# Second attention block: value projection moved to plain float32, with a kept float32 transposed activation and a repacked staged weight layout

A Trainium2 kernel in raw Bass, reviewed for correctness before it was run.

## The reference

~~~python
import numpy as np
import jax
import jax.numpy as jnp
def _softmax(x, axis=-1):
    return jax.nn.softmax(x, axis=axis)
def _gelu(x):
    return jax.nn.gelu(x, approximate=True)
def _silu(x):
    return jax.nn.silu(x)
def _sigmoid(x):
    return jax.nn.sigmoid(x)
def _layernorm(x, axis=-1, eps=1e-05):
    m = jnp.mean(x, axis=axis, keepdims=True)
    v = jnp.var(x, axis=axis, keepdims=True)
    return (x - m) / jnp.sqrt(v + eps)
def _scatter_add(tgt, idx, src, axis=0):
    return tgt.at[idx].add(src)
def _segment_sum(src, seg, n):
    return jax.ops.segment_sum(src, seg, n)
kernel_name = 'mk_hybrid_d1_jaxref_r8_b0eea7'
def setup_inputs(seed: int=0):
    np.random.seed(seed)
    _w = jnp.asarray
    def _L0_attn_a_setup():
        import jax, jax.numpy as jnp
        import numpy as np
        B, S, D = (4, 512, 128)
        GROUP = 32
        HEAD = 128
        INNER = 256
        key = jax.random.key(seed)
        ks = jax.random.split(key, 16)
        s = 0.02
        return {'x': jax.random.normal(ks[0], (B, S, D), jnp.float32), 'Wv': jax.random.normal(ks[1], (D, INNER), jnp.float32) * s, 'bv': jnp.zeros((INNER,), jnp.float32), 'Wg': jax.random.normal(ks[2], (D, INNER), jnp.float32) * s, 'bg': jnp.zeros((INNER,), jnp.float32), 'Win': jax.random.normal(ks[3], (D, HEAD), jnp.float32) * s, 'bin_': jnp.zeros((HEAD,), jnp.float32), 'Wout': jax.random.normal(ks[4], (INNER, D), jnp.float32) * s, 'bout': jnp.zeros((D,), jnp.float32), 'g_qq': 1.0 + jax.random.normal(ks[5], (HEAD,), jnp.float32) * s, 'b_qq': jnp.zeros((HEAD,), jnp.float32), 'g_qk': 1.0 + jax.random.normal(ks[6], (HEAD,), jnp.float32) * s, 'b_qk': jnp.zeros((HEAD,), jnp.float32), 'g_lq': 1.0 + jax.random.normal(ks[7], (HEAD,), jnp.float32) * s, 'b_lq': jnp.zeros((HEAD,), jnp.float32), 'g_lk': 1.0 + jax.random.normal(ks[8], (HEAD,), jnp.float32) * s, 'b_lk': jnp.zeros((HEAD,), jnp.float32)}
    _L0_attn_a_in = _L0_attn_a_setup()
    def _L0_attn_b_setup():
        import jax, jax.numpy as jnp
        import numpy as np
        B, S, D = (2, 256, 128)
        H, P = (16, 64)
        NUM_OUT = 128
        key = jax.random.key(seed)
        ks = jax.random.split(key, 9)
        sc = 0.05
        return {'x': jax.random.normal(ks[0], (B, S, D), jnp.float32), 'q_w': jax.random.normal(ks[1], (H, P, D), jnp.float32) * sc, 'q_b': jax.random.normal(ks[2], (H, 1, P), jnp.float32) * sc, 'k_w': jax.random.normal(ks[3], (H, P, D), jnp.float32) * sc, 'k_b': jax.random.normal(ks[4], (H, 1, P), jnp.float32) * sc, 'v_w': jax.random.normal(ks[5], (H, P, D), jnp.float32) * sc, 'v_b': jax.random.normal(ks[6], (H, 1, P), jnp.float32) * sc, 'l_w': jax.random.normal(ks[7], (NUM_OUT, P * H), jnp.float32) * sc, 'l_b': jax.random.normal(ks[8], (1, NUM_OUT), jnp.float32) * sc}
    _L0_attn_b_in = _L0_attn_b_setup()
    def _L0_ffn_setup():
        import jax, jax.numpy as jnp
        import numpy as np
        K = 2
        CAP_FACTOR = 1.25
        key = jax.random.key(seed)
        ks = jax.random.split(key, 6)
        B, T, C, H, E = (8, 256, 128, 512, 8)
        return {'x': jax.random.normal(ks[0], (B, T, C), dtype=jnp.float32), 'Wr': jax.random.normal(ks[1], (C, E), dtype=jnp.float32) * 0.02, 'W1': jax.random.normal(ks[2], (E, C, H), dtype=jnp.float32) * 0.02, 'b1': jax.random.normal(ks[3], (E, H), dtype=jnp.float32) * 0.02, 'W2': jax.random.normal(ks[4], (E, H, C), dtype=jnp.float32) * 0.02, 'b2': jax.random.normal(ks[5], (E, C), dtype=jnp.float32) * 0.02}
    _L0_ffn_in = _L0_ffn_setup()
    _d = {'L0_attn_a_x': _L0_attn_a_in['x'], 'L0_attn_a_Wv': _L0_attn_a_in['Wv'], 'L0_attn_a_bv': _L0_attn_a_in['bv'], 'L0_attn_a_Wg': _L0_attn_a_in['Wg'], 'L0_attn_a_bg': _L0_attn_a_in['bg'], 'L0_attn_a_Win': _L0_attn_a_in['Win'], 'L0_attn_a_bin_': _L0_attn_a_in['bin_'], 'L0_attn_a_Wout': _L0_attn_a_in['Wout'], 'L0_attn_a_bout': _L0_attn_a_in['bout'], 'L0_attn_a_g_qq': _L0_attn_a_in['g_qq'], 'L0_attn_a_b_qq': _L0_attn_a_in['b_qq'], 'L0_attn_a_g_qk': _L0_attn_a_in['g_qk'], 'L0_attn_a_b_qk': _L0_attn_a_in['b_qk'], 'L0_attn_a_g_lq': _L0_attn_a_in['g_lq'], 'L0_attn_a_b_lq': _L0_attn_a_in['b_lq'], 'L0_attn_a_g_lk': _L0_attn_a_in['g_lk'], 'L0_attn_a_b_lk': _L0_attn_a_in['b_lk'], 'L0_attn_b_q_w': _L0_attn_b_in['q_w'], 'L0_attn_b_q_b': _L0_attn_b_in['q_b'], 'L0_attn_b_k_w': _L0_attn_b_in['k_w'], 'L0_attn_b_k_b': _L0_attn_b_in['k_b'], 'L0_attn_b_v_w': _L0_attn_b_in['v_w'], 'L0_attn_b_v_b': _L0_attn_b_in['v_b'], 'L0_attn_b_l_w': _L0_attn_b_in['l_w'], 'L0_attn_b_l_b': _L0_attn_b_in['l_b'], 'L0_ffn_Wr': _L0_ffn_in['Wr'], 'L0_ffn_W1': _L0_ffn_in['W1'], 'L0_ffn_b1': _L0_ffn_in['b1'], 'L0_ffn_W2': _L0_ffn_in['W2'], 'L0_ffn_b2': _L0_ffn_in['b2']}
    _x0 = _d['L0_attn_a_x']
    _d['L0_attn_a_x'] = jax.random.normal(jax.random.fold_in(jax.random.key(seed), 1), (4, 1024, 128), dtype=_x0.dtype)
    del _x0
    return _d
def reference(L0_attn_a_x, L0_attn_a_Wv, L0_attn_a_bv, L0_attn_a_Wg, L0_attn_a_bg, L0_attn_a_Win, L0_attn_a_bin_, L0_attn_a_Wout, L0_attn_a_bout, L0_attn_a_g_qq, L0_attn_a_b_qq, L0_attn_a_g_qk, L0_attn_a_b_qk, L0_attn_a_g_lq, L0_attn_a_b_lq, L0_attn_a_g_lk, L0_attn_a_b_lk, L0_attn_b_q_w, L0_attn_b_q_b, L0_attn_b_k_w, L0_attn_b_k_b, L0_attn_b_v_w, L0_attn_b_v_b, L0_attn_b_l_w, L0_attn_b_l_b, L0_ffn_Wr, L0_ffn_W1, L0_ffn_b1, L0_ffn_W2, L0_ffn_b2):
    def _L0_attn_a_ref(x, Wv, bv, Wg, bg, Win, bin_, Wout, bout, g_qq, b_qq, g_qk, b_qk, g_lq, b_lq, g_lk, b_lk):
        import jax, jax.numpy as jnp
        import numpy as np
        B, S, D = (4, 512, 128)
        GROUP = 32
        HEAD = 128
        INNER = 256
        b, s, d = x.shape
        g = s // GROUP
        xc = x.reshape(b, g, GROUP, d)
        v = jax.nn.silu(xc @ Wv + bv)
        gate = jax.nn.silu(xc @ Wg + bg)
        x_ = jax.nn.silu(xc @ Win + bin_)
        quad_q = x_ * g_qq + b_qq
        quad_k = x_ * g_qk + b_qk
        lin_q = x_ * g_lq + b_lq
        lin_k = x_ * g_lk + b_lk
        scale = jnp.asarray(INNER ** 0.5, x.dtype)
        attn = jnp.einsum('bgns,bgms->bgnm', quad_q, quad_k) / scale
        causal_mask = jnp.triu(jnp.ones((GROUP, GROUP), bool), 1)
        attn = jnp.where(causal_mask, 0.0, attn)
        attn = jnp.square(jax.nn.relu(attn))
        v_quad = jnp.einsum('bgnm,bgme->bgne', attn, v)
        kv = jnp.einsum('bgcs,bgce->bgse', lin_k, v)
        kv = jnp.cumsum(kv, axis=1) - kv
        v_lin = jnp.einsum('bgcs,bgse->bgce', lin_q, kv)
        o = (v_quad + v_lin) * gate
        o = o @ Wout + bout
        return o.reshape(b, s, d)
    def _L0_attn_b_ref(x, q_w, q_b, k_w, k_b, v_w, v_b, l_w, l_b):
        import jax, jax.numpy as jnp
        import numpy as np
        B, S, D = (2, 256, 128)
        H, P = (16, 64)
        NUM_OUT = 128
        q = jnp.einsum('bsd,hpd->bhsp', x, q_w) + q_b
        k = jnp.einsum('bsd,hpd->bhsp', x, k_w) + k_b
        v = jnp.einsum('bsd,hpd->bhsp', x, v_w) + v_b
        scores = jnp.einsum('bhqp,bhkp->bhqk', q, k) / jnp.sqrt(jnp.float32(P))
        attn = jax.nn.softmax(scores, axis=2)
        ctx = jnp.einsum('bhqk,bhkp->bqhp', attn, v)
        concat = ctx.reshape(ctx.shape[0], ctx.shape[1], H * P)
        out = concat @ l_w.T + l_b
        return out
    def _L0_ffn_ref(x, Wr, W1, b1, W2, b2):
        import jax, jax.numpy as jnp
        import numpy as np
        K = 2
        CAP_FACTOR = 1.25
        B, T, C = x.shape
        E = Wr.shape[1]
        capacity = int(T / E * CAP_FACTOR)
        probs = jax.nn.softmax(x @ Wr, axis=-1)
        topk_probs, topk_experts = jax.lax.top_k(probs, K)
        S = T * K
        e_flat = topk_experts.reshape(B, S)
        p_flat = topk_probs.reshape(B, S)
        x_rep = jnp.repeat(x, K, axis=1)
        onehot = jax.nn.one_hot(e_flat, E, dtype=jnp.int32)
        pos_all = jnp.cumsum(onehot, axis=1) - onehot
        pos = jnp.take_along_axis(pos_all, e_flat[..., None], axis=-1)[..., 0]
        keep = pos < capacity
        pos_c = jnp.minimum(pos, capacity - 1)
        b_idx = jnp.broadcast_to(jnp.arange(B)[:, None], (B, S))
        buf = jnp.zeros((E, B, capacity, C), dtype=x.dtype)
        buf = buf.at[e_flat, b_idx, pos_c].add(x_rep * keep[..., None].astype(x.dtype))
        h = jax.nn.relu(jnp.einsum('ebnc,ech->ebnh', buf, W1) + b1[:, None, None, :])
        y = jnp.einsum('ebnh,ehc->ebnc', h, W2) + b2[:, None, None, :]
        y_tok = y[e_flat, b_idx, pos_c]
        y_tok = y_tok * keep[..., None].astype(x.dtype) * p_flat[..., None]
        out = y_tok.reshape(B, T, K, C).sum(axis=2)
        return out
    x = L0_attn_a_x
    x = x + _L0_attn_a_ref(_layernorm(x, axis=-1), L0_attn_a_Wv, L0_attn_a_bv, L0_attn_a_Wg, L0_attn_a_bg, L0_attn_a_Win, L0_attn_a_bin_, L0_attn_a_Wout, L0_attn_a_bout, L0_attn_a_g_qq, L0_attn_a_b_qq, L0_attn_a_g_qk, L0_attn_a_b_qk, L0_attn_a_g_lq, L0_attn_a_b_lq, L0_attn_a_g_lk, L0_attn_a_b_lk)
    x = x + _L0_ffn_ref(_layernorm(x, axis=-1), L0_ffn_Wr, L0_ffn_W1, L0_ffn_b1, L0_ffn_W2, L0_ffn_b2)
    x = x + _L0_attn_b_ref(_layernorm(x, axis=-1), L0_attn_b_q_w, L0_attn_b_q_b, L0_attn_b_k_w, L0_attn_b_k_b, L0_attn_b_v_w, L0_attn_b_v_b, L0_attn_b_l_w, L0_attn_b_l_b)
    x = x + _L0_ffn_ref(_layernorm(x, axis=-1), L0_ffn_Wr, L0_ffn_W1, L0_ffn_b1, L0_ffn_W2, L0_ffn_b2)
    return x
_drawn_inputs = setup_inputs
def setup_inputs(seed=0):
    import zlib
    import numpy as np
    out = dict(_drawn_inputs(seed))
    spreads = {'L0_attn_a_bv': (0.0, 0.1),
     'L0_attn_a_bg': (0.0, 0.1),
     'L0_attn_a_bin_': (0.0, 0.1),
     'L0_attn_a_bout': (0.0, 0.1),
     'L0_attn_a_b_qq': (0.0, 0.1),
     'L0_attn_a_b_qk': (0.0, 0.1),
     'L0_attn_a_b_lq': (0.0, 0.1),
     'L0_attn_a_b_lk': (0.0, 0.1)}
    factors = {}
    for name, (base, spread) in spreads.items():
        noise = np.random.default_rng([zlib.crc32(name.encode()), seed]).standard_normal(out[name].shape)
        drawn = base * np.exp(spread * noise) if base else spread * noise
        out[name] = jnp.asarray(drawn.astype(out[name].dtype))
    for name, factor in factors.items():
        out[name] = (out[name] * factor).astype(out[name].dtype)
    return out
~~~

## The kernel before

This version passed the check below.

Parts that the change does not touch are left out, as marked.

~~~python
from contextlib import ExitStack
import concourse.bass as bass
from concourse import mybir
F32 = mybir.dt.float32
F32R = mybir.dt.float32r
BF16 = mybir.dt.bfloat16
U32 = mybir.dt.uint32
I32 = mybir.dt.int32
ALU = mybir.AluOpType
ACT = mybir.ActivationFunctionType
X_AXIS = mybir.AxisListType.X
P = 128
B = 4
S = 1024
T = S // P
HALF = 512
GROUP = 32
INNER = 256
EH = INNER // P
E = 8
CAP = int(S / E * 1.25)
HID = 512
HC = HID // P
SLOTS = E * CAP
ST = SLOTS // P
HEADS = 16
HD = 64
PAIRS = HEADS // 2
EPS = 1e-5
NEWTON = 3
SKIPPED = float(4 * B * SLOTS)
WQ, WK, WV, LO, BQ, BK, BV, WCOLS = 0, P, 2 * P, 3 * P, 6 * P, 6 * P + 1, 6 * P + 2, 7 * P + 2
def bass_hybrid(nc, x, wv, bv, wg, win, wout, bout, cols_a, wr, w1, b1, w2, b2, wqkv, bqk, bvv, wl, bl, out):
    with ExitStack() as keep:
        def sb(name, shape, dt=F32, stack=keep):
            return stack.enter_context(nc.sbuf_tensor(name, shape, dt))
        def sem(name):
            return keep.enter_context(nc.semaphore(name))
        bank = keep.enter_context(nc.psum_tensor("bank", [P, 8, HALF], F32))
        xres = sb("xres", [P, B * T, P])
        xhat = sb("xhat", [P, T, P])
        xhat_r = sb("xhat_r", [P, T, P])
        xT_hi = sb("xT_hi", [P, S], F32R)
        xT_lo = sb("xT_lo", [P, S], F32R)
        xT_r = sb("xT_r", [P, S])
        ident = sb("ident", [P, P])
        stats = sb("stats", [P, 2 * T, 6])
        meanvar = sb("meanvar", [P, 2 * T, 2])
        rstd = sb("rstd", [P, 2 * T])
        half_var = sb("half_var", [P, 2 * T])
        varp = sb("varp", [P, 2 * T])
        newton = sb("newton", [P, 2 * T])
        magic = sb("magic", [P, 2 * T], I32)
        w1_sb = sb("w1_sb", [P, E, HID])
        w2_sb = sb("w2_sb", [P, E, HC, P])
# ... lines 56 to 65 left out
        xslots = nc.dram_tensor("xslots", [B * SLOTS, P], F32, kind="Internal").ap()
        wpairs = nc.dram_tensor("wpairs", [PAIRS * P, WCOLS], F32, kind="Internal").ap()
        yslots = nc.dram_tensor("yslots", [B * SLOTS, P], F32, kind="Internal").ap()
# ... lines 69 to 71 left out
        load_f = sem("load_f")
        load_w = [sem("load_w0"), sem("load_w1")]
        a_split = sem("a_split")
        w_split = sem("w_split")
        w_stored = sem("w_stored")
        consts = sem("consts")
        pool_step = sem("pool_step")
        dve_step = sem("dve_step")
        zeroed = sem("zeroed")
        ln_xhat = sem("ln_xhat")
        ln_tr = sem("ln_tr")
        ln_xT = sem("ln_xT")
        ln_lo = sem("ln_lo")
        a_xproj, a_gproj, a_vproj, a_lktr = sem("a_xproj"), sem("a_gproj"), sem("a_vproj"), sem("a_lktr")
        a_sq, a_sl, a_kv, a_o, a_out = sem("a_sq"), sem("a_sl"), sem("a_kv"), sem("a_o"), sem("a_out")
        a_xs, a_gs, a_v, a_lkt, a_usq = sem("a_xs"), sem("a_gs"), sem("a_v"), sem("a_lkt"), sem("a_usq")
        a_feat, a_vbias, a_u, a_at = sem("a_feat"), sem("a_vbias"), sem("a_u"), sem("a_at")
        a_state, a_gated, a_res = sem("a_state"), sem("a_gated"), sem("a_res")
        f_lg, f_pos, f_str, f_h, f_y, f_ytr = (sem(n) for n in ("f_lg", "f_pos", "f_str", "f_h", "f_y", "f_ytr"))
        f_sub, f_exp, f_m, f_idx = sem("f_sub"), sem("f_exp"), sem("f_m"), sem("f_idx")
        f_xs, f_ha, f_hd, f_ya, f_ys = (sem(n) for n in ("f_xs", "f_ha", "f_hd", "f_ya", "f_ys"))
        f_sc, f_ld, f_st, f_ga, f_comb = (sem(n) for n in ("f_sc", "f_ld", "f_st", "f_ga", "f_comb"))
        c_stage = [sem("c_stage0"), sem("c_stage1")]
        c_proj, c_hi, c_pev, c_dup = (sem(n) for n in ("c_proj", "c_hi", "c_pev", "c_dup"))
        c_qk, c_max, c_exp, c_vs, c_av = (sem(n) for n in ("c_qk", "c_max", "c_exp", "c_vs", "c_av"))
# ... lines 97 to 102 left out
        class Steps:
            def __init__(self, engine, s):
                self.engine, self.sem, self.n = engine, s, 0
            def wait(self):
                self.engine.wait_ge(self.sem, self.n)
            def done(self, ins):
                self.n = self.n + 1
                ins.then_inc(self.sem, 1)
            def then(self, ins):
                self.done(ins)
                self.wait()
        per_row = {
            ln_xhat: T, ln_tr: T, ln_xT: 2, ln_lo: 2,
            a_xproj: 2, a_gproj: 4, a_vproj: T, a_lktr: T, a_sq: T, a_sl: T, a_kv: T - 1, a_o: 2 * T, a_out: T,
            a_xs: 2, a_gs: 4, a_v: 4, a_lkt: 2, a_usq: 2, a_feat: 4, a_vbias: 4, a_u: 2, a_at: 2, a_state: T - 1,
            a_gated: 4, a_res: 2,
            f_lg: 1, f_pos: 1, f_str: ST, f_h: 2 * E, f_y: E, f_ytr: ST, f_sub: 1, f_exp: 1, f_m: 1, f_idx: 1,
            f_xs: 3, f_ha: E, f_hd: E, f_ya: E, f_ys: 3, f_ld: 16, f_st: 16, f_comb: 2 * T,
            c_stage[0]: 8 * PAIRS, c_stage[1]: 8 * PAIRS, c_proj: 6 * PAIRS, c_hi: 8 * PAIRS, c_pev: 6 * PAIRS, c_dup: 32 * PAIRS,
            c_qk: 2 * T * PAIRS, c_max: 2 * T * PAIRS, c_exp: 2 * T * PAIRS, c_vs: T * PAIRS, c_av: T * PAIRS,
            c_ctx: 2 * PAIRS, c_out: 2 * PAIRS, c_res: 2 * PAIRS,
        }
        LN_ROUTE, LN_MAIN = 0, 5
        def norms_vector(v, step, norms, m=None):
            def row_tile(b, t):
                return xres[:, bass.ds(b * T + t, 1), :].rearrange("p a c -> p (a c)")
# ... lines 129 to 136 left out
            y, z = rstd[:, 0:w], newton[:, 0:w]
            step.then(nc.vector.tensor_scalar(varp[:, 0:w], meanvar[:, 0:w, 1], EPS, None, ALU.add))
            step.done(nc.vector.tensor_scalar(half_var[:, 0:w], varp[:, 0:w], -0.5, None, ALU.mult))
            step.then(nc.vector.tensor_scalar(z.bitcast(I32), varp[:, 0:w].bitcast(I32), 1, None, ALU.arith_shift_right))
            step.then(nc.vector.tensor_tensor(y.bitcast(I32), magic[:, 0:w], z.bitcast(I32), ALU.subtract))
            for _ in range(NEWTON):
                step.then(nc.vector.tensor_tensor(z, y, y, ALU.mult))
                step.then(nc.vector.tensor_tensor(z, z, half_var[:, 0:w], ALU.mult))
                step.then(nc.vector.scalar_tensor_tensor(out=y, in0=z, scalar=1.5, in1=y, op0=ALU.add, op1=ALU.mult))
            if m is not None:
                hold(v, f_ld, 16 * m)
            for i, (n, b, xh) in enumerate(norms):
                if not (isinstance(n, int) and n == 1):
                    v.wait_ge(ln_tr, (n - 1) * T)
                for t in range(T):
                    c = i * T + t
                    nc.vector.tensor_scalar(xh[:, t, :], row_tile(b, t), meanvar[:, c, 0:1], rstd[:, c:c + 1],
                                            ALU.subtract, ALU.mult).then_inc(ln_xhat, 1)
        def bias_vector(v, step, n, b, bias):
            xb = xres[:, bass.ds(b * T, T), :]
            v.wait_ge(ln_xhat, (n + 1) * T)
            step.done(nc.vector.tensor_tensor(xb, xb, bias[:].unsqueeze(1).to_broadcast([P, T, P]), ALU.add))
        def xT_lo_vector(v, n):
            for h in range(2):
                v.wait_ge(ln_xT, 2 * n + h + 1)
                c = slice(h * HALF, (h + 1) * HALF)
                nc.vector.tensor_tensor(xT_lo[:, c], bank[:, LN_MAIN + h, :], xT_hi[:, c].bitcast(F32),
                                        ALU.subtract).then_inc(ln_lo, 1)
        def ln_tensor(pe, n, xh, bk):
            for t in range(T):
                pe.wait_ge(ln_xhat, n * T + t + 1)
                nc.tensor.transpose(bank[:, bk + t // 4, (t % 4) * P:(t % 4 + 1) * P], xh[:, t, :], ident[:]).then_inc(ln_tr, 1)
        def ln_scalar(a, n, dst, bk):
            for h in range(2):
                a.wait_ge(ln_tr, n * T + 4 * (h + 1))
                nc.scalar.activation(dst[:, h * HALF:(h + 1) * HALF], bank[:, bk + h, :], ACT.Copy).then_inc(ln_xT, 1)
        def cols(i, n=P):
            return slice(i * n, (i + 1) * n)
        stage_f = keep
        def small(name, dt=F32):
# ... lines 177 to 196 left out
        TR = [(2, 0, 4), (3, 4, 8), (4, 8, ST)]
        def over_e(t):
            return t.unsqueeze(2).to_broadcast([P, T, E])
        def logits_tensor(pe, m, n):
            pe.wait_ge(ln_xT, 2 * n + 2)
            for t in range(T):
                ins = nc.tensor.matmul(bank[:, 0, t * E:(t + 1) * E], xT_r[:, cols(t)], wr_sb[:], start=True, stop=True)
# ... lines 204 to 212 left out
        def experts_tensor(pe, m, beside):
            pe.wait_ge(f_ld, 16 * (m + 1))
            for bk, lo, hi in TR:
                for i in range(lo, hi):
                    nc.tensor.transpose(bank[:, bk, cols(i - lo)], slots_sb[:, i, :], ident[:]).then_inc(f_str, 1)
            pe.wait_ge(f_xs, 3 * (m + 1))
            def up(e):
# ... lines 220 to 240 left out
            pe.wait_ge(f_ya, E * (m + 1))
            for bk, lo, hi in TR:
                for i in range(lo, hi):
                    nc.tensor.transpose(bank[:, bk, cols(i - lo)], yT[:, cols(i)], ident[:]).then_inc(f_ytr, 1)
        def behind_tensor(pe, m, n, with_experts):
            def beside(e):
# ... lines 247 to 254 left out
            else:
                for e in (3, 4, 7):
                    beside(e)
            ln_tensor(pe, n + 1, xhat, LN_MAIN)
        def last_behind_tensor(pe, m, n):
            def beside(e):
# ... lines 261 to 267 left out
            nc.scalar.activation(ex[:], lg[:], ACT.Exp).then_inc(f_exp, 1)
        def behind_scalar(a, m, n, with_experts):
            def beside(e):
                if e == 3:
                    ln_scalar(a, n, xT_r, LN_ROUTE)
                if e == 5:
                    probs_scalar(a, m)
            if with_experts:
                experts_scalar(a, m - 1, beside)
            else:
                for e in (3, 5):
                    beside(e)
            ln_scalar(a, n + 1, xT_hi, LN_MAIN)
        def last_behind_scalar(a, m, n):
            ln_scalar(a, n, xT_r, LN_ROUTE)
            probs_scalar(a, m)
            experts_scalar(a, m - 1, lambda e: None)
        def experts_scalar(a, m, beside):
            for bk, lo, hi in TR:
                a.wait_ge(f_str, ST * m + hi)
                nc.scalar.activation(xsT[:, lo * P:hi * P], bank[:, bk, 0:(hi - lo) * P], ACT.Copy).then_inc(f_xs, 1)
            def hidden(e):
                if e >= 2:
                    a.wait_ge(f_y, E * m + e - 1)
                for c in range(HC):
# ... lines 293 to 306 left out
            answer(E - 1)
            for bk, lo, hi in TR:
                a.wait_ge(f_ytr, ST * m + hi)
                nc.scalar.activation(slots_sb[:, lo:hi, :], bank[:, bk, 0:(hi - lo) * P].rearrange("p (t c) -> p t c", c=P),
                                     ACT.Copy).then_inc(f_ys, 1)
        def route_vector(v, step, m, b):
            v.wait_ge(f_lg, m + 1)
            logits = bank[:, 0, 0:T * E].rearrange("p (t e) -> p t e", e=E)
            step.then(nc.vector.tensor_reduce(nmax[:], logits, X_AXIS, ALU.max))
            nc.vector.tensor_tensor(lg[:], logits, over_e(nmax[:]), ALU.subtract).then_inc(f_sub, 1)
            v.wait_ge(f_exp, m + 1)
            step.then(nc.vector.tensor_reduce(rsum[:], ex[:], X_AXIS, ALU.add))
# ... lines 319 to 333 left out
            pos = bank[:, 1, 0:T * E].rearrange("p (t e) -> p t e", e=E)
            step.done(nc.vector.tensor_scalar(keepmat[:], pos, float(CAP), None, ALU.is_lt))
            step.then(nc.vector.tensor_scalar(tmp[:], pos, float(CAP - 1), None, ALU.min))
            step.then(nc.vector.tensor_tensor(rowmat[:], tmp[:],
                                              rowbase[:, bass.ds(b, 1), :].to_broadcast([P, T, E]), ALU.add))
# ... lines 339 to 348 left out
        ROUTE_STEPS = 4 + 5 + 1 + 5 + 3 + 4 + 3
        def norm_steps(rows):
            return rows * T + 5 + 3 * NEWTON
        def combine_tiles(v, step, m, b, k, tiles):
            if k == 0 and tiles[0] == 0:
                step.then(nc.vector.tensor_copy(wtok[:].rearrange("p k t -> p (k t)"),
                                                wtok_ring[:, bass.ds(b, 1), :].rearrange("p a c -> p (a c)")))
                hold(v, f_ga, 256 * m)
            if k == 1 and tiles[0] == 0:
                hold(v, f_comb, 2 * T * m + T)
            for t in tiles:
# ... lines 360 to 366 left out
        def scatter(p, m):
            hold(p, f_idx, m + 1)
            for k in range(2):
                for t in range(T):
                    nc.gpsimd.indirect_dma_start(out=xslots[:, :], out_offset=bass.IndirectOffsetOnAxis(ap=row_s[:, k, t:t + 1], axis=0),
                                                 in_=xhat_r[:, t, :], in_offset=None,
                                                 bounds_check=B * SLOTS - 1, oob_is_err=False).then_inc(f_sc, 16)
        def gather(p, step, m, b):
# ... lines 375 to 378 left out
            for k in range(2):
                for t in range(T):
                    nc.gpsimd.indirect_dma_start(out=yg[:, k, t, :], out_offset=None, in_=yslots[:, :],
                                                 in_offset=bass.IndirectOffsetOnAxis(ap=row_g[:, k, t:t + 1], axis=0),
                                                 bounds_check=B * SLOTS - 1, oob_is_err=False).then_inc(f_ga, 16)
        def load_slots(sp, m, b):
            hold(sp, f_st, 16 * m)
            hold(sp, f_sc, 256 * m)
            sp.dma_start(slots_sb[:], xslots[bass.ds(b * SLOTS, SLOTS), :].rearrange("(i p) c -> p i c", p=P)).then_inc(f_ld, 16)
        def store_slots(sp, m, b):
            hold(sp, f_ys, 3 * (m + 1))
            sp.dma_start(yslots[bass.ds(b * SLOTS, SLOTS), :].rearrange("(i p) c -> p i c", p=P), slots_sb[:]).then_inc(f_st, 16)
        stage_a = ExitStack()
        wa_sb = sb("wa_sb", [P, P + 2 * INNER], stack=stage_a)
        wa_hi, wa_lo = (sb(n, [P, P + 2 * INNER], F32R, stack=stage_a) for n in ("wa_hi", "wa_lo"))
        WG, WVA = P, P + INNER
        w_raw = [sb(f"w_raw{i}", [P, 3 * P], stack=stage_a) for i in range(2)]
        w_parts = [sb(f"w_parts{i}", [P, WCOLS], F32R, stack=stage_a) for i in range(2)]
        wout_sb = sb("wout_sb", [P, EH, P], stack=stage_a)
        bv_sb = sb("bv_sb", [P, INNER], stack=stage_a)
        ca = sb("ca", [P, 11], stack=stage_a)
        m_quad = sb("m_quad", [P, P], stack=stage_a)
        m_lin = sb("m_lin", [P, P], stack=stage_a)
        base = sb("base", [P, S], stack=stage_a)
        qqT, qkT, lqT, lkT = (sb(n, [P, S], stack=stage_a) for n in ("qqT", "qkT", "lqT", "lkT"))
        gateT = sb("gateT", [P, EH, S], stack=stage_a)
        vact = sb("vact", [P, T, INNER], stack=stage_a)
        lk = sb("lk", [P, T, P], stack=stage_a)
        relu_m = sb("relu_m", [P, S], stack=stage_a)
        attnT = sb("attnT", [P, S], stack=stage_a)
        state = sb("state", [P, T, INNER], stack=stage_a)
        KV_BANK = [2, 2, 3, 3, 4, 4, 5]
        def a_tensor(pe, r, n):
            if not (isinstance(r, int) and r <= 2):
                pe.wait_ge(f_ys, 3 * (r - 1))
            for h in range(2):
                pe.wait_ge(ln_xT, 2 * n + h + 1)
                x_hi, x_lo, o = xT_hi[:, cols(h, HALF)], xT_lo[:, cols(h, HALF)], bank[:, 2 + h, :]
                nc.tensor.matmul(o, wa_hi[:, 0:P], x_hi, start=True, stop=False)
                nc.tensor.matmul(o, wa_lo[:, 0:P], x_hi, start=False, stop=False)
                pe.wait_ge(ln_lo, n + h + 2)
                nc.tensor.matmul(o, wa_hi[:, 0:P], x_lo, start=False, stop=True).then_inc(a_xproj, 1)
            for e in range(EH):
                c = slice(WG + e * P, WG + (e + 1) * P)
                for h in range(2):
                    x_hi, x_lo, o = xT_hi[:, cols(h, HALF)], xT_lo[:, cols(h, HALF)], bank[:, 4 + 2 * e + h, :]
                    nc.tensor.matmul(o, wa_hi[:, c], x_hi, start=True, stop=False)
                    nc.tensor.matmul(o, wa_lo[:, c], x_hi, start=False, stop=False)
                    nc.tensor.matmul(o, wa_hi[:, c], x_lo, start=False, stop=True).then_inc(a_gproj, 1)
            pe.wait_ge(f_idx, r)
            for t in range(T):
                if t == 4:
                    pe.wait_ge(a_xs, 2 * r + 2)
                x_hi, x_lo, o = xT_hi[:, cols(t)], xT_lo[:, cols(t)], bank[:, t // 2, cols(t % 2, INNER)]
                nc.tensor.matmul(o, x_hi, wa_hi[:, WVA:], start=True, stop=False)
                nc.tensor.matmul(o, x_hi, wa_lo[:, WVA:], start=False, stop=False)
                nc.tensor.matmul(o, x_lo, wa_hi[:, WVA:], start=False, stop=True).then_inc(a_vproj, 1)
            pe.wait_ge(a_gs, 4 * r + 2)
            pe.wait_ge(a_feat, 4 * r + 1)
# ... lines 438 to 471 left out
        def a_scalar(a, r):
            for h in range(2):
                a.wait_ge(a_xproj, 2 * r + h + 1)
                nc.scalar.activation(base[:, cols(h, HALF)], bank[:, 2 + h, :], ACT.Silu, bias=ca[:, 2:3]).then_inc(a_xs, 1)
            for e in range(EH):
                for h in range(2):
                    a.wait_ge(a_gproj, 4 * r + 2 * e + h + 1)
                    nc.scalar.activation(gateT[:, e, cols(h, HALF)], bank[:, 4 + 2 * e + h, :], ACT.Silu,
                                         bias=ca[:, e:e + 1]).then_inc(a_gs, 1)
            for k in range(4):
                a.wait_ge(a_vbias, 4 * r + k + 1)
                nc.scalar.activation(vact[:, 2 * k:2 * k + 2, :], vact[:, 2 * k:2 * k + 2, :], ACT.Silu).then_inc(a_v, 1)
            for h in range(2):
                a.wait_ge(a_lktr, T * r + 4 * (h + 1))
                nc.scalar.activation(lk[:, 4 * h:4 * h + 4, :], bank[:, 4 + h, :].rearrange("p (t c) -> p t c", c=P),
                                     ACT.Copy).then_inc(a_lkt, 1)
            for h in range(2):
                a.wait_ge(a_u, 2 * r + h + 1)
                nc.scalar.activation(relu_m[:, cols(h, HALF)], relu_m[:, cols(h, HALF)], ACT.Square).then_inc(a_usq, 1)
        def split_vector(v, step, b):
            for i in range(2):
                v.wait_ge(load_w[i], 48 * (b + 1))
                hi, lo = w_parts[i][:, 0:LO], w_parts[i][:, LO:2 * LO]
                bq = w_parts[i][:, BQ:BQ + 1].bitcast(F32)
                step.done(nc.vector.tensor_scalar(w_raw[i][:, WQ:WQ + P], w_raw[i][:, WQ:WQ + P], HD ** -0.5, None, ALU.mult))
                step.then(nc.vector.tensor_scalar(bq, bq, HD ** -0.5, None, ALU.mult))
                step.then(nc.vector.tensor_copy(hi, w_raw[i][:]))
                nc.vector.tensor_tensor(lo, w_raw[i][:], hi.bitcast(F32), ALU.subtract).then_inc(w_split, 1)
        def split_loads(sp, b):
            for i in range(2):
                biases, pair = w_parts[i][:, BQ:].bitcast(F32), 2 * b + i
                sp.dma_start(w_raw[i][:], wqkv[:, pair, :]).then_inc(load_w[i], 16)
                sp.dma_start(biases[:, 0:2], bqk[:, pair, :]).then_inc(load_w[i], 16)
                sp.dma_start(biases[:, 2:], bvv[pair, :].partition_broadcast(P)).then_inc(load_w[i], 16)
        def split_stores(sp, b):
            for i in range(2):
                pair = 2 * b + i
                sp.wait_ge(w_split, pair + 1)
                sp.dma_start(wpairs[pair * P:(pair + 1) * P, :], w_parts[i][:].bitcast(F32)).then_inc(w_stored, 16)
        def a_vector(v, step, r, n, b):
            xT_lo_vector(v, n)
            bias_vector(v, step, n, b, bout_sb)
            split_vector(v, step, b)
            v.wait_ge(a_xs, 2 * r + 2)
# ... lines 516 to 521 left out
            for h in range(2):
                v.wait_ge(a_sq, T * r + 4 * (h + 1))
                nc.vector.scalar_tensor_tensor(
                    out=relu_m[:, cols(h, HALF)].rearrange("p (t c) -> p t c", c=P),
                    in0=bank[:, 6 + h, :].rearrange("p (t c) -> p t c", c=P), scalar=0.0,
                    in1=m_quad[:].unsqueeze(1).to_broadcast([P, 4, P]), op0=ALU.max, op1=ALU.mult).then_inc(a_u, 1)
            for h in range(2):
                v.wait_ge(a_sl, T * r + 4 * (h + 1))
                step.done(nc.vector.tensor_tensor(
                    attnT[:, cols(h, HALF)].rearrange("p (t c) -> p t c", c=P),
                    bank[:, h, :].rearrange("p (t c) -> p t c", c=P),
                    m_lin[:].unsqueeze(1).to_broadcast([P, 4, P]), ALU.mult))
            step.wait()
            for h in range(2):
                v.wait_ge(a_usq, 2 * r + h + 1)
                nc.vector.tensor_tensor(attnT[:, cols(h, HALF)], relu_m[:, cols(h, HALF)], attnT[:, cols(h, HALF)],
                                        ALU.add).then_inc(a_at, 1)
            for t in range(1, T):
# ... lines 540 to 546 left out
            for e in range(EH):
                for h in range(2):
                    v.wait_ge(a_o, 2 * T * r + T * e + 4 * (h + 1))
                    nc.vector.tensor_tensor(gateT[:, e, cols(h, HALF)], bank[:, (6 if e == 0 else 0) + h, :],
                                            gateT[:, e, cols(h, HALF)], ALU.mult).then_inc(a_gated, 1)
            for h in range(2):
                v.wait_ge(a_out, T * r + 4 * (h + 1))
                xr = xres[:, bass.ds(b * T + 4 * h, 4), :]
                nc.vector.tensor_tensor(xr, bank[:, 2 + h, :].rearrange("p (t c) -> p t c", c=P), xr, ALU.add).then_inc(a_res, 1)
            hold(v, a_res, 2 * r + 2)
        stage_a.close()
        stage_c = ExitStack()
        ws = [sb(f"ws{i}", [P, WCOLS], F32R, stack=stage_c) for i in range(2)]
        qst = [[sb(f"q{i}{h}", [P, 2, S], F32R, stack=stage_c) for h in range(2)] for i in range(2)]
        kst = [[sb(f"k{i}{h}", [P, S], F32R, stack=stage_c) for h in range(2)] for i in range(2)]
# ... lines 562 to 567 left out
        ctxT = sb("ctxT", [P, S], stack=stage_c)
        SC = [(0, 1), (2, 3)]
        CX = (4, 5)
        PJ = (6, 7)
        FIRST_PJ = (7, 2, 3, 4, 6, 5)
        SPAN = 2 * T
        def rows(h):
            return slice(h * HD, (h + 1) * HD)
        def project(pe, par, pi, k, bk, n=None):
            w = ws[par]
            if k == 0:
                pe.wait_ge(c_stage[par], 8 * (pi - par + 2))
            if k < 4:
                c, x_hi, x_lo = WQ if k < 2 else WK, xT_hi[:, cols(k % 2, HALF)], xT_lo[:, cols(k % 2, HALF)]
                nc.tensor.matmul(bank[:, bk, :], w[:, c:c + P], x_hi, start=True, stop=False)
                nc.tensor.matmul(bank[:, bk, :], w[:, LO + c:LO + c + P], x_hi, start=False, stop=False)
                if n is not None and k < 2:
                    pe.wait_ge(ln_lo, n + k + 2)
                ins = nc.tensor.matmul(bank[:, bk, :], w[:, c:c + P], x_lo, start=False, stop=True)
            else:
                for t in range(4):
                    x_hi, x_lo = xT_hi[:, cols(4 * (k - 4) + t)], xT_lo[:, cols(4 * (k - 4) + t)]
                    nc.tensor.matmul(bank[:, bk, cols(t)], x_hi, w[:, WV:WV + P], start=True, stop=False)
                    nc.tensor.matmul(bank[:, bk, cols(t)], x_hi, w[:, LO + WV:LO + WV + P], start=False, stop=False)
                    ins = nc.tensor.matmul(bank[:, bk, cols(t)], x_lo, w[:, WV:WV + P], start=False, stop=True)
            ins.then_inc(c_proj, 1)
        def out_tensor(pe, pi, pair_row, n, last):
            if n == 0:
                pe.wait_ge(c_ctx, 2 * (pi + 1))
            if last:
                pe.wait_ge(c_res, 2 * pi - 1 + n)
            else:
                pe.wait_ge(c_pev, 6 * (pi + 3) - 1 + n)
            for t in range(4):
                ins = nc.tensor.matmul(bank[:, PJ[n], cols(t)], ctxT[:, cols(4 * n + t)],
                                       wl_sb[:, bass.ds(pair_row, 1), :].rearrange("p a c -> p (a c)"), start=True, stop=True)
            ins.then_inc(c_out, 1)
        def out_vector(v, pi, b, n):
# ... lines 606 to 609 left out
            nc.vector.tensor_tensor(xr, bank[:, PJ[n], :].rearrange("p (t c) -> p t c", c=P), xr, ALU.add).then_inc(c_res, 1)
        def proj_hi(a, par, pr_i, k, bk):
            w = ws[par]
            a.wait_ge(c_proj, 6 * pr_i + k + 1)
            for h in range(2):
                r = rows(h)
                dst = qst[par][h][r, 0, cols(k % 2, HALF)] if k < 2 else kst[par][h][r, cols(k % 2, HALF)]
                bias = (w[r, BQ:BQ + 1] if k < 2 else w[r, BK:BK + 1]).bitcast(F32)
                nc.scalar.activation(dst, bank[r, bk, :], ACT.Identity, bias=bias).then_inc(c_hi, 1)
        def proj_lo(v, par, pr_i, k, bk):
            w = ws[par]
            if k >= 4:
                v.wait_ge(c_proj, 6 * pr_i + k + 1)
                nc.vector.tensor_tensor(vst[par][:, 4 * (k - 4):4 * (k - 3), :],
                                        bank[:, bk, :].rearrange("p (t c) -> p t c", c=P),
                                        w[:, BV:BV + P].bitcast(F32).unsqueeze(1).to_broadcast([P, 4, P]), ALU.add).then_inc(c_pev, 1)
                return
            for h in range(2):
                r, o = rows(h), rows(1 - h)
                v.wait_ge(c_hi, 8 * pr_i + 2 * k + h + 1)
                if k < 2:
                    hi, lo = qst[par][h][r, 0, cols(k, HALF)], qst[par][h][r, 1, cols(k, HALF)]
                    bias = w[r, BQ:BQ + 1].bitcast(F32)
                else:
                    hi, lo = kst[par][h][r, cols(k - 2, HALF)], kst[par][h][o, cols(k - 2, HALF)]
                    bias = w[r, BK:BK + 1].bitcast(F32)
                ins = nc.vector.scalar_tensor_tensor(out=lo, in0=bank[r, bk, :], scalar=bias, in1=hi.bitcast(F32),
                                                     op0=ALU.add, op1=ALU.subtract)
            ins.then_inc(c_pev, 1)
        def q_copy(sp, par, pr_i):
# ... lines 640 to 644 left out
        def scores(pe, par, j, g, first=False):
            for h in range(2):
                if not first:
                    pe.wait_ge(c_exp, 2 * g + h - 1)
                for n in range(2):
                    o = bank[:, SC[h][n], :]
                    kk = kst[par][h][:, cols(j)]
                    nc.tensor.matmul(o, kk, qst[par][h][:, 0, cols(n, HALF)], start=True, stop=False)
                    ins = nc.tensor.matmul(o, kk, qst[par][h][:, 1, cols(n, HALF)], start=False, stop=True)
                ins.then_inc(c_qk, 1)
# ... lines 655 to 685 left out
        def c_body_tensor(pe, g0, pair0, pair_row, first, last):
            for s, par, j, g, pi in steps_of(g0, pair0):
                if not (last and s == SPAN - 1):
                    if j == T - 1:
                        pe.wait_ge(c_dup, 32 * (pi + 2))
                        pe.wait_ge(c_pev, 6 * (pi + 1) + 4)
                        scores(pe, 1 - par, 0, g + 1)
                    else:
                        scores(pe, par, j + 1, g + 1)
                if j < 6 and not (last and par == 1):
                    if j < 2:
                        pe.wait_ge(c_res, 2 * (pi - 2) + j + 1)
                    else:
                        pe.wait_ge(c_pev, 6 * (pi + 1) + j - 1)
                    project(pe, 1 - par, pi + 1, j, PJ[j % 2])
                if j >= 6 and not (first and par == 0):
                    out_tensor(pe, pi - 1, pair_row + par - 1, j - 6, last and par == 1)
                context(pe, j, g, pi)
        def ctx_evac(a, pi):
            a.wait_ge(c_av, T * (pi + 1))
            a.wait_ge(c_out, 2 * pi)
            for n in range(2):
                nc.scalar.activation(ctxT[:, cols(n, HALF)], bank[:, CX[n], :], ACT.Copy).then_inc(c_ctx, 1)
        def c_body_scalar(a, g0, pair0, first, last):
            for s, par, j, g, pi in steps_of(g0, pair0):
                if j == 0 and not (first and par == 0):
                    ctx_evac(a, pi - 1)
                if 1 <= j < 5 and not (last and par == 1):
                    proj_hi(a, 1 - par, pi + 1, j - 1, PJ[(j - 1) % 2])
                if not (last and s == SPAN - 1):
                    if j == 0 or (last and par == 1):
                        a.wait_ge(c_av, g)
                    score_exp(a, g + 1, (j + 1) % 2)
        def c_body_vector(v, step, g0, pair0, b, first, last, m=None, b_comb=None):
            for s, par, j, g, pi in steps_of(g0, pair0):
                if not (last and s == SPAN - 1):
                    score_max(v, g + 1, (j + 1) % 2)
                if j == 0 and not first:
                    out_vector(v, pi - 2, b, 1)
                if 1 <= j < 7 and not (last and par == 1):
                    proj_lo(v, 1 - par, pi + 1, j - 1, PJ[(j - 1) % 2])
                if j == T - 1 and not (first and par == 0):
                    out_vector(v, pi - 1, b, 0)
                if not (last and s == SPAN - 1):
                    v.wait_ge(c_av, g)
                    scale_v(v, step, (par + (j + 1) // T) % 2, (j + 1) % T, g + 1)
                if last and par == 1:
                    combine_tiles(v, step, m, b_comb, j // 4, [2 * (j % 4), 2 * (j % 4) + 1])
        MIDDLE = PAIRS // 2 - 2
        def c_tensor(pe, r, n):
            pe.wait_ge(ln_xT, 2 * n + 2)
            pe.wait_ge(f_ys, 3 * (r + B - 1))
            g0, p0 = PAIRS * T * r, PAIRS * r
            for k in range(6):
                project(pe, 0, p0, k, FIRST_PJ[k], n)
            pe.wait_ge(c_dup, 32 * (p0 + 1))
            pe.wait_ge(c_pev, 6 * p0 + 4)
            scores(pe, 0, 0, g0, first=True)
            pe.wait_ge(c_pev, 6 * p0 + 6)
            c_body_tensor(pe, g0, p0, 0, True, False)
            with pe.Fori(1, 1 + MIDDLE) as it:
                c_body_tensor(pe, g0 + SPAN * it, p0 + 2 * it, 2 * it, False, False)
            it = 1 + MIDDLE
# ... lines 749 to 800 left out
        ITER_A = [0, 1]
# ... lines 802 to 846 left out
        def _(p):
# ... lines 848 to 863 left out
            for g in range(P // GROUP):
                r = slice(g * GROUP, (g + 1) * GROUP)
                step.then(nc.gpsimd.memset(m_quad[r, r], float(INNER) ** -0.5))
                if g < P // GROUP - 1:
# ... lines 868 to 883 left out
                scatter(p, b + 1)
            with p.Fori(0, B) as b:
                step.n = begin + B - 2 + b
                gather(p, step, B + b - 1, (b + 2) % B)
                scatter(p, B + b + 1)
            step.n = begin + 2 * B - 2
            gather(p, step, 2 * B - 1, B - 2)
            gather(p, step, 2 * B, B - 1)
        @block.scalar
        def _(a):
            a.wait_ge(consts, 1)
            a.wait_ge(load_a, 112)
            ln_scalar(a, 1, xT_hi, LN_MAIN)
            for k in ITER_A:
                a_scalar(a, k + 1)
                if k == 1:
                    a.wait_ge(load_f, 112)
                behind_scalar(a, k + 1, 2 * k + 2, k > 0)
            with a.Fori(2, B) as b:
                a_scalar(a, b + 1)
                behind_scalar(a, b + 1, 2 * b + 2, True)
            with a.Fori(0, B - 1) as b:
                c_scalar(a, b + 1)
                behind_scalar(a, B + b + 1, 2 * (B + b) + 2, True)
            c_scalar(a, B)
            last_behind_scalar(a, 2 * B, 4 * B)
            experts_scalar(a, 2 * B, lambda e: None)
        @block.vector
        def _(v):
# ... lines 913 to 917 left out
            step.then(nc.vector.tensor_copy(wa_hi[:], wa_sb[:]))
            nc.vector.tensor_tensor(wa_lo[:], wa_sb[:], wa_hi[:].bitcast(F32), ALU.subtract).then_inc(a_split, 1)
            for k in ITER_A:
                a_vector(v, step, k + 1, 2 * k + 1, k)
# ... lines 922 to 947 left out
        def _(pe):
            pe.wait_ge(consts, 1)
            pe.wait_ge(load_a, 112)
            ln_tensor(pe, 1, xhat, LN_MAIN)
            pe.wait_ge(a_split, 1)
            for k in ITER_A:
# ... lines 954 to 966 left out
ZEROED = 2 * 16 * (B * ST // T)
def kernel(**inputs):
# ... lines 969 to 988 left out
    args = {n: nc.dram_tensor("in_" + n, a.shape, mybir.dt.from_np(a.dtype), kind="ExternalInput").ap() for n, a in arrays.items()}
    result = nc.dram_tensor("out_x", (B * S, P), F32, kind="ExternalOutput").ap()
# ... lines 991 to 994 left out
~~~

## The change

The value projection of the 16-head block ran as three float32r matmuls over high/low splits of the activations and weights. It becomes one float32 matmul per 128-column tile, reading a new float32 buffer `xT` and unsplit value weights. ScalarE copies the transposed norm out of PSUM into `xT` and rounds it into `xT_hi`; VectorE forms `xT_lo` from the two SBUF copies, so it no longer reads the norm banks. Only the Q and K weights are still split, so each staged weight record shrinks from `7 * P + 2` to `6 * P + 2` columns, and a new semaphore `ln_hi` announces `xT_hi`.

~~~diff
--- before.py
+++ after.py
@@ -28,9 +28,9 @@
 PAIRS = HEADS // 2
 EPS = 1e-5
 NEWTON = 3
 SKIPPED = float(4 * B * SLOTS)
-WQ, WK, WV, LO, BQ, BK, BV, WCOLS = 0, P, 2 * P, 3 * P, 6 * P, 6 * P + 1, 6 * P + 2, 7 * P + 2
+WQ, WK, LO, WV, BQ, BK, BV, WCOLS = 0, P, 2 * P, 4 * P, 5 * P, 5 * P + 1, 5 * P + 2, 6 * P + 2
 def bass_hybrid(nc, x, wv, bv, wg, win, wout, bout, cols_a, wr, w1, b1, w2, b2, wqkv, bqk, bvv, wl, bl, out):
     with ExitStack() as keep:
         def sb(name, shape, dt=F32, stack=keep):
             return stack.enter_context(nc.sbuf_tensor(name, shape, dt))
@@ -39,8 +39,9 @@
         bank = keep.enter_context(nc.psum_tensor("bank", [P, 8, HALF], F32))
         xres = sb("xres", [P, B * T, P])
         xhat = sb("xhat", [P, T, P])
         xhat_r = sb("xhat_r", [P, T, P])
+        xT = sb("xT", [P, S])
         xT_hi = sb("xT_hi", [P, S], F32R)
         xT_lo = sb("xT_lo", [P, S], F32R)
         xT_r = sb("xT_r", [P, S])
         ident = sb("ident", [P, P])
@@ -80,8 +81,9 @@
         zeroed = sem("zeroed")
         ln_xhat = sem("ln_xhat")
         ln_tr = sem("ln_tr")
         ln_xT = sem("ln_xT")
+        ln_hi = sem("ln_hi")
         ln_lo = sem("ln_lo")
         a_xproj, a_gproj, a_vproj, a_lktr = sem("a_xproj"), sem("a_gproj"), sem("a_vproj"), sem("a_lktr")
         a_sq, a_sl, a_kv, a_o, a_out = sem("a_sq"), sem("a_sl"), sem("a_kv"), sem("a_o"), sem("a_out")
         a_xs, a_gs, a_v, a_lkt, a_usq = sem("a_xs"), sem("a_gs"), sem("a_v"), sem("a_lkt"), sem("a_usq")
@@ -111,9 +113,9 @@
             def then(self, ins):
                 self.done(ins)
                 self.wait()
         per_row = {
-            ln_xhat: T, ln_tr: T, ln_xT: 2, ln_lo: 2,
+            ln_xhat: T, ln_tr: T, ln_xT: 2, ln_hi: 2, ln_lo: 2,
             a_xproj: 2, a_gproj: 4, a_vproj: T, a_lktr: T, a_sq: T, a_sl: T, a_kv: T - 1, a_o: 2 * T, a_out: T,
             a_xs: 2, a_gs: 4, a_v: 4, a_lkt: 2, a_usq: 2, a_feat: 4, a_vbias: 4, a_u: 2, a_at: 2, a_state: T - 1,
             a_gated: 4, a_res: 2,
             f_lg: 1, f_pos: 1, f_str: ST, f_h: 2 * E, f_y: E, f_ytr: ST, f_sub: 1, f_exp: 1, f_m: 1, f_idx: 1,
@@ -155,14 +157,20 @@
         def bias_vector(v, step, n, b, bias):
             xb = xres[:, bass.ds(b * T, T), :]
             v.wait_ge(ln_xhat, (n + 1) * T)
             step.done(nc.vector.tensor_tensor(xb, xb, bias[:].unsqueeze(1).to_broadcast([P, T, P]), ALU.add))
+        def xT_scalar(a, n):
+            for h in range(2):
+                c = slice(h * HALF, (h + 1) * HALF)
+                a.wait_ge(ln_tr, n * T + 4 * (h + 1))
+                nc.scalar.activation(xT[:, c], bank[:, LN_MAIN + h, :], ACT.Copy).then_inc(ln_xT, 1)
+                a.wait_ge(ln_xT, 2 * n + h + 1)
+                nc.scalar.activation(xT_hi[:, c], xT[:, c], ACT.Copy).then_inc(ln_hi, 1)
         def xT_lo_vector(v, n):
             for h in range(2):
-                v.wait_ge(ln_xT, 2 * n + h + 1)
                 c = slice(h * HALF, (h + 1) * HALF)
-                nc.vector.tensor_tensor(xT_lo[:, c], bank[:, LN_MAIN + h, :], xT_hi[:, c].bitcast(F32),
-                                        ALU.subtract).then_inc(ln_lo, 1)
+                v.wait_ge(ln_hi, n + h + 2)
+                nc.vector.tensor_tensor(xT_lo[:, c], xT[:, c], xT_hi[:, c].bitcast(F32), ALU.subtract).then_inc(ln_lo, 1)
         def ln_tensor(pe, n, xh, bk):
             for t in range(T):
                 pe.wait_ge(ln_xhat, n * T + t + 1)
                 nc.tensor.transpose(bank[:, bk + t // 4, (t % 4) * P:(t % 4 + 1) * P], xh[:, t, :], ident[:]).then_inc(ln_tr, 1)
@@ -276,9 +284,9 @@
                 experts_scalar(a, m - 1, beside)
             else:
                 for e in (3, 5):
                     beside(e)
-            ln_scalar(a, n + 1, xT_hi, LN_MAIN)
+            xT_scalar(a, n + 1)
         def last_behind_scalar(a, m, n):
             ln_scalar(a, n, xT_r, LN_ROUTE)
             probs_scalar(a, m)
             experts_scalar(a, m - 1, lambda e: None)
@@ -391,9 +399,9 @@
         stage_a = ExitStack()
         wa_sb = sb("wa_sb", [P, P + 2 * INNER], stack=stage_a)
         wa_hi, wa_lo = (sb(n, [P, P + 2 * INNER], F32R, stack=stage_a) for n in ("wa_hi", "wa_lo"))
         WG, WVA = P, P + INNER
-        w_raw = [sb(f"w_raw{i}", [P, 3 * P], stack=stage_a) for i in range(2)]
+        w_raw = [sb(f"w_raw{i}", [P, LO], stack=stage_a) for i in range(2)]
         w_parts = [sb(f"w_parts{i}", [P, WCOLS], F32R, stack=stage_a) for i in range(2)]
         wout_sb = sb("wout_sb", [P, EH, P], stack=stage_a)
         bv_sb = sb("bv_sb", [P, INNER], stack=stage_a)
         ca = sb("ca", [P, 11], stack=stage_a)
@@ -411,9 +419,9 @@
         def a_tensor(pe, r, n):
             if not (isinstance(r, int) and r <= 2):
                 pe.wait_ge(f_ys, 3 * (r - 1))
             for h in range(2):
-                pe.wait_ge(ln_xT, 2 * n + h + 1)
+                pe.wait_ge(ln_hi, n + h + 2)
                 x_hi, x_lo, o = xT_hi[:, cols(h, HALF)], xT_lo[:, cols(h, HALF)], bank[:, 2 + h, :]
                 nc.tensor.matmul(o, wa_hi[:, 0:P], x_hi, start=True, stop=False)
                 nc.tensor.matmul(o, wa_lo[:, 0:P], x_hi, start=False, stop=False)
                 pe.wait_ge(ln_lo, n + h + 2)
@@ -489,19 +497,20 @@
                 a.wait_ge(a_u, 2 * r + h + 1)
                 nc.scalar.activation(relu_m[:, cols(h, HALF)], relu_m[:, cols(h, HALF)], ACT.Square).then_inc(a_usq, 1)
         def split_vector(v, step, b):
             for i in range(2):
-                v.wait_ge(load_w[i], 48 * (b + 1))
-                hi, lo = w_parts[i][:, 0:LO], w_parts[i][:, LO:2 * LO]
+                v.wait_ge(load_w[i], 64 * (b + 1))
+                raw, hi, lo = w_raw[i][:, 0:LO], w_parts[i][:, 0:LO], w_parts[i][:, LO:2 * LO]
                 bq = w_parts[i][:, BQ:BQ + 1].bitcast(F32)
                 step.done(nc.vector.tensor_scalar(w_raw[i][:, WQ:WQ + P], w_raw[i][:, WQ:WQ + P], HD ** -0.5, None, ALU.mult))
                 step.then(nc.vector.tensor_scalar(bq, bq, HD ** -0.5, None, ALU.mult))
-                step.then(nc.vector.tensor_copy(hi, w_raw[i][:]))
-                nc.vector.tensor_tensor(lo, w_raw[i][:], hi.bitcast(F32), ALU.subtract).then_inc(w_split, 1)
+                step.then(nc.vector.tensor_copy(hi, raw))
+                nc.vector.tensor_tensor(lo, raw, hi.bitcast(F32), ALU.subtract).then_inc(w_split, 1)
         def split_loads(sp, b):
             for i in range(2):
                 biases, pair = w_parts[i][:, BQ:].bitcast(F32), 2 * b + i
-                sp.dma_start(w_raw[i][:], wqkv[:, pair, :]).then_inc(load_w[i], 16)
+                sp.dma_start(w_raw[i][:], wqkv[:, pair, 0:LO]).then_inc(load_w[i], 16)
+                sp.dma_start(w_parts[i][:, WV:WV + P].bitcast(F32), wqkv[:, pair, LO:]).then_inc(load_w[i], 16)
                 sp.dma_start(biases[:, 0:2], bqk[:, pair, :]).then_inc(load_w[i], 16)
                 sp.dma_start(biases[:, 2:], bvv[pair, :].partition_broadcast(P)).then_inc(load_w[i], 16)
         def split_stores(sp, b):
             for i in range(2):
@@ -576,8 +585,10 @@
         def project(pe, par, pi, k, bk, n=None):
             w = ws[par]
             if k == 0:
                 pe.wait_ge(c_stage[par], 8 * (pi - par + 2))
+            if n is not None and k == 1:
+                pe.wait_ge(ln_hi, n + 3)
             if k < 4:
                 c, x_hi, x_lo = WQ if k < 2 else WK, xT_hi[:, cols(k % 2, HALF)], xT_lo[:, cols(k % 2, HALF)]
                 nc.tensor.matmul(bank[:, bk, :], w[:, c:c + P], x_hi, start=True, stop=False)
                 nc.tensor.matmul(bank[:, bk, :], w[:, LO + c:LO + c + P], x_hi, start=False, stop=False)
@@ -585,12 +596,10 @@
                     pe.wait_ge(ln_lo, n + k + 2)
                 ins = nc.tensor.matmul(bank[:, bk, :], w[:, c:c + P], x_lo, start=False, stop=True)
             else:
                 for t in range(4):
-                    x_hi, x_lo = xT_hi[:, cols(4 * (k - 4) + t)], xT_lo[:, cols(4 * (k - 4) + t)]
-                    nc.tensor.matmul(bank[:, bk, cols(t)], x_hi, w[:, WV:WV + P], start=True, stop=False)
-                    nc.tensor.matmul(bank[:, bk, cols(t)], x_hi, w[:, LO + WV:LO + WV + P], start=False, stop=False)
-                    ins = nc.tensor.matmul(bank[:, bk, cols(t)], x_lo, w[:, WV:WV + P], start=False, stop=True)
+                    ins = nc.tensor.matmul(bank[:, bk, cols(t)], xT[:, cols(4 * (k - 4) + t)], w[:, WV:WV + P].bitcast(F32),
+                                           start=True, stop=True)
             ins.then_inc(c_proj, 1)
         def out_tensor(pe, pi, pair_row, n, last):
             if n == 0:
                 pe.wait_ge(c_ctx, 2 * (pi + 1))
@@ -732,9 +741,9 @@
                 if last and par == 1:
                     combine_tiles(v, step, m, b_comb, j // 4, [2 * (j % 4), 2 * (j % 4) + 1])
         MIDDLE = PAIRS // 2 - 2
         def c_tensor(pe, r, n):
-            pe.wait_ge(ln_xT, 2 * n + 2)
+            pe.wait_ge(ln_hi, n + 2)
             pe.wait_ge(f_ys, 3 * (r + B - 1))
             g0, p0 = PAIRS * T * r, PAIRS * r
             for k in range(6):
                 project(pe, 0, p0, k, FIRST_PJ[k], n)
@@ -892,9 +901,9 @@
         @block.scalar
         def _(a):
             a.wait_ge(consts, 1)
             a.wait_ge(load_a, 112)
-            ln_scalar(a, 1, xT_hi, LN_MAIN)
+            xT_scalar(a, 1)
             for k in ITER_A:
                 a_scalar(a, k + 1)
                 if k == 1:
                     a.wait_ge(load_f, 112)
~~~

## The check

The check is the build for the chip, then a run in the instruction-level simulator with its race detector on. The run must end, and the outputs must be finite and agree with the reference within bounds. The ways it can end:

A. it passes
B. a data race: two accesses to the same memory (SBUF, PSUM or DRAM) that nothing orders, a PSUM bank conflict among them
C. a semaphore race: a wait that different increments can meet, or an increment or clear that is not ordered with a wait and can change what the wait sees
D. deadlock or hang: instructions wait on each other for ever, whether the build finds the cycle, the simulator stops, or the run times out
E. NaN or inf turns up in an output or on the way
F. wrong values: finite, but they differ from the reference by more than the check allows
G. a read of memory that was never written or still holds another tile's data, or an access out of bounds
H. the build refuses the kernel: no space, an operand or instruction that the hardware rules do not allow, or a check of the builder such as low-precision accumulation
I. the chip stops the program with an error

## The review, before the run

**`ln_hi` counts.** Waits for the first row start one row's worth high (`a_scalar(a, k + 1)`, first norm `n = 1`), so `per_row` acts as a preset, and `ln_hi: 2` is added there. Only main norms (n = 1, 3, 5, …) raise it, twice each. At n = 1 the values are 3 and 4, and the wait `n + h + 2` asks for 3 and 4. At n = 9, the first row of the second block, four norms have added 8 to the preset 2, so the halves reach 11 and 12, again `n + h + 2`. `ln_xT` still rises by two for every norm, so `logits_tensor`'s `2 * n + 2` holds.

**`xT` write and reads.** ScalarE writes a half, waits `a.wait_ge(ln_xT, 2 * n + h + 1)` on its own increment, then reads it. VectorE reads after `ln_hi`, which follows that wait. TensorE's value projection (k = 4, 5) reads all of `xT` after k = 1 waited `ln_hi` for `n + 3`. That increment follows both `xT` copies.

**`xT` and `xT_hi` reuse.** The next overwrite waits on `ln_tr` of the next main norm. Those transposes follow every projection of the row in TensorE order, and the Trainium skill's TensorE page says matmuls complete in program order. VectorE's reads are closed through `ln_lo`, which TensorE awaits for both halves in both blocks.

**The weaker start in `c_tensor`.** It used to wait for both halves and now waits `ln_hi >= n + 2`, half 0 only. k = 0 reads `xT_hi` columns 0 to 511 and writes bank 7. The k == 1 wait on `n + 3` precedes any read of half 1. ScalarE may then still be reading bank 6, but `FIRST_PJ = (7, 2, 3, 4, 6, 5)` puts banks 6 and 5 at k = 4 and 5, after that wait. In `a_tensor`, banks 5 and 6 are rewritten by the gate projection only after both `ln_hi` waits. No quadrant of a bank is shared by two engines at once, the hazard on the Trainium skill's PSUM page.

**Layout.** High parts occupy 0:2P, low parts 2P:4P, V 4P:5P, the two biases 5P and 5P+1, and the V bias 5P+2:6P+2, which is `WCOLS`. `w[:, LO + c:LO + c + P]` gives 2P and 3P for Q and K. `wqkv[:, pair, LO:]` is the old V third 2P:3P. The V region is DMA-written and read through `.bitcast(F32)`, as the bias columns already were.

**Weight loads.** There are four DMAs of 16 per slot and trip, and the wait becomes `64 * (b + 1)`. The new V load lands in `w_parts` beside the bias loads and inherits their reuse guard. The store waits on `w_split`, which follows the 64 count.

**Shared addresses of `stage_a` and `stage_c`.** `ws` shrinks to 6160 bytes and still lies inside the 7680 bytes of `wa_sb`, `wa_hi` and `wa_lo`. The `qst` tiles still cover `w_raw` and `w_parts`, as before. They are first written after a projection, which itself follows the next norm. No early write gains a new victim: `stage_a` ends 2048 bytes earlier after its own saving, while later `stage_c` tensors move down only 1024.

**Space.** This deserves the least trust, because several allocations are not shown. `xT` adds 4096 bytes per partition, and the second stage gives back 1024. Estimating the hidden expert and softmax buffers gives about 200,000 bytes, against roughly 208 KiB (212,992 bytes) usable on the Trainium skill's SBUF page. It should fit, but the estimate is loose. A hidden use of `WV` or `LO` in host packing would also hurt, but concatenating three P-wide blocks needs neither.

**Numerics.** `xT` is a straight copy of the PSUM transpose, so hi and lo are unchanged. A float32 V product is at least as accurate as the three-term split. Logits and the output projection already use float32 matmuls, so operand types are legal. Each V tile is a complete `start=True, stop=True` group in its own columns.

**Deadlock.** ScalarE's new wait is on its own earlier instruction. TensorE and VectorE wait only on ScalarE, which needs only `ln_tr`. No cycle appears.

A 83%, B 4%, C 2%, D 2%, E 1%, F 2%, G 1%, H 4%, I 1%

Forecast: A.

## The result

The version passed the check.

## Which parts matter

Each of these was run through the same check:

- the change without its part at lines 503 to 580 (from `sp.dma_start(w_raw[i][:], wqkv[:, pair, :]).then_inc(load_w[i], 16)`) of the kernel before: was refused by the build ("AssertionError: in_.size() = 49152, out.size() = 32768 in_.shape = (128, 384), out.shape = (128, 256) /   line 997, in kernel: bass_hybrid(nc, **args, out=result) /   line 808, in bass_hybrid: @block.sync")
- the change without its part at lines 589 to 896 (from `x_hi, x_lo = xT_hi[:, cols(4 * (k - 4) + t)], xT_lo[:, cols(4 * (k - 4`) of the kernel before: was refused by the build ("IndexError: slice (Some(768), Some(896), None) for dimension 1 is out of range [0, 770] for [128, 770] /   line 958, in bass_hybrid: @block.tensor /   line 973, in _: c_tensor(pe, b + 1, 2 * (B + b) + 1)")

## Why

The change holds because the consumers of the rounded activation moved to a new semaphore that rises after the rounding, and because the weight record and its visible readers were repacked together.

**Two-step copy.** `ln_xT` now rises when `xT` is written, before `xT_hi` exists. ScalarE waits on its own increment, `a.wait_ge(ln_xT, 2 * n + h + 1)`, then rounds and raises `ln_hi`. VectorE, `a_tensor` and `c_tensor` all wait on `ln_hi`. Had `c_tensor` kept `pe.wait_ge(ln_xT, 2 * n + 2)`, that wait alone would not cover the rounding of half 1. Not run.

**Counts.** Only main norms, the odd `n`, raise `ln_hi`, twice each. With the preset of 2 inferred from `per_row`, n = 1 gives 3 and 4, n = 3 gives 5 and 6, and n = 9 gives 11 and 12. These are exactly `n + h + 2`. Without the new `per_row` entry, the first row would reach only 2 while the waits ask for 3 and 4, so TensorE and VectorE would wait for ever. Not run.

**Early start in the second block.** `pe.wait_ge(ln_hi, n + 2)` covers half 0 only. Projection k = 0 reads that half and writes bank 7. Before k = 1, `pe.wait_ge(ln_hi, n + 3)` covers half 1, and also the ScalarE reads of banks 5 and 6, which come earlier. `FIRST_PJ = (7, 2, 3, 4, 6, 5)` keeps those two banks for k = 4 and 5. An order that put bank 6 first would let TensorE write it while ScalarE may still read it. Not run.

**Reuse of `xT`.** TensorE reads it in the value projections, and the next overwrite waits for `ln_tr` of the next main norm. Those transposes come later in TensorE's program. VectorE's reads are covered because TensorE waits for `ln_lo` of both halves before going on.

**Layout.** Highs fill 0 to 256, lows 256 to 512, V 512 to 640, the two bias columns 640 and 641, and the V bias 642 to 770. The run without the loads part was refused with `in_.shape = (128, 384), out.shape = (128, 256)`: the old whole-record DMA no longer fits `w_raw`. This also shows the source record is 384 wide, so `wqkv[:, pair, LO:]` is the 128-column V block. The run without the later part was refused with `slice (Some(768), Some(896), None)` against a width of 770: the old `LO + WV` low slice runs past the record.

**Load count.** Four DMAs of 16 per slot match `v.wait_ge(load_w[i], 64 * (b + 1))`. Leaving 48 there would let the split, and then the store, proceed with `16 * (b + 1)` increments missing. Not run.

**What stays open.** Both left-out runs stopped in the build, so they say nothing about the order of accesses. The first part also held the `ln_hi` wait before k = 1 in `project`, and the second part the `ln_hi` wait at the start of `c_tensor` and the `xT_scalar(a, 1)` call; none of these was tested alone. No error figure is printed, so the accuracy of the float32 value product is known only to lie within the bounds. The preset of `per_row` and part of the SBUF allocation are in lines left out; the pass agrees with the counts and shows that the space suffices.

## On a chip

No run on a chip is shown, so the accuracy and speed of the float32 value matmuls there stay open. The semaphore waits that keep TensorE off banks 5 and 6 while ScalarE reads them are in the code and do not depend on timing; for the numbers on silicon, nothing is shown.

## The review in hindsight

The forecast was right. Two steps decided it.

The first was counting `ln_hi` with its preset: 3 and 4 at n = 1, then 11 and 12 at n = 9. The second was following the weaker wait in `c_tensor` through k = 0 and k = 1, and then through `FIRST_PJ` to the banks ScalarE may still be reading. Those were two of the places where a race or a hang could have entered.

The widths in the layout paragraph are borne out by both left-out runs. The 384-wide source in the first tool message confirms that `LO:` selects 128 columns, and the 770 in the second is the record width the review computed.

The review trusted space least, on a loose estimate; the build accepted the kernel, so that doubt is closed. The estimate could not be tighter with the allocations left out.

One real flaw is the sentence "A float32 V product is at least as accurate as the three-term split." Nothing shown states the precision of either form on TensorE. The pass shows agreement within the bounds, not that ranking.

## What to carry to other kernels

When a staged record is repacked, recompute every slice, DMA width and wait count from the new offsets. Here the old whole-record DMA and the old low-part slice were each refused by the build, but a slice that still fits the new width would not be refused for its width. When one more DMA joins a semaphore, raise the wait by its full 16 for each trip counted, since a smaller count does not say that all the data has landed, and check that no later trip's DMA can add to the count early.
